# A change to a kernel

A Trainium2 kernel in raw Bass. Each change is traced through the code before it is run; then its result is given, and at the end why.

## The inputs

The reference program's inputs, by name, type and shape:

~~~text
x: float32 [32, 96, 48, 48]
L0_conv_in_proj_w: float32 [96, 96]
L0_conv_in_proj_b: float32 [96]
L0_conv_skip_w: float32 [1, 1, 5]
L0_conv_skip_b: float32 [1]
L0_conv_conv2d_w: float32 [96, 1, 3, 3]
L0_conv_conv2d_b: float32 [96]
L0_conv_local_w: float32 [96, 1, 3, 3]
L0_conv_local_b: float32 [96]
L0_conv_bn_gamma: float32 [96]
L0_conv_bn_beta: float32 [96]
L0_conv_x_proj_w: float32 [2, 38, 96]
L0_conv_dt_projs_w: float32 [2, 96, 6]
L0_conv_dt_projs_b: float32 [2, 96]
L0_conv_A_logs: float32 [192, 16]
L0_conv_Ds: float32 [192]
L0_conv_norm_gamma: float32 [96]
L0_conv_norm_beta: float32 [96]
L0_conv_out_proj_w: float32 [96, 96]
L0_conv_out_proj_b: float32 [96]
L0_ffn_W1: float32 [384, 96]
L0_ffn_b1: float32 [384]
L0_ffn_W2: float32 [96, 384]
L0_ffn_b2: float32 [96]
L1_conv_weight: float32 [96, 96, 3, 3]
L1_conv_bias: float32 [96]
L1_conv_offset_w: float32 [18, 96, 3, 3]
L1_conv_offset_b: float32 [18]
L1_conv_mask_w: float32 [9, 96, 3, 3]
L1_conv_mask_b: float32 [9]
L1_ffn_W1: float32 [384, 96]
L1_ffn_b1: float32 [384]
L1_ffn_W2: float32 [96, 384]
L1_ffn_b2: float32 [96]
~~~

## The kernel

This version passes the check below. Parts that the changes do not touch are left out, as marked.

~~~python
import numpy as np
import concourse.bass as bass
from concourse import mybir
from contextlib import ExitStack
F32 = mybir.dt.float32
BF16 = mybir.dt.bfloat16
F16 = mybir.dt.float16
FP8 = mybir.dt.float8e5
I32 = mybir.dt.int32
ALU = mybir.AluOpType
ACT = mybir.ActivationFunctionType
AX = mybir.AxisListType
IMAGES, C, H, W = 32, 96, 48, 48
L = H * W
PH, PW = H + 2, W + 2
CH = 8 * W
NCH = L // CH
P = 128
NT = L // P
K, N, DTR = 2, 16, 6
SC = 2 * CH
NSC = L // SC
HID = 4 * C
NHID = HID // P
TAPS = 9
# ... lines 26 to 59 left out
def build_program(nc, I, out, B=IMAGES):
    with ExitStack() as top:
        def sbt(ctx, name, shape, dt=F32):
            return ctx.enter_context(nc.sbuf_tensor(name, shape, dt))
        def sems(ctx, *names):
            got = {n: ctx.enter_context(nc.semaphore(n)) for n in names}
            return got
        ps = top.enter_context(nc.psum_tensor("ps", [P, 8, 512], F32))
        sorted_dram = nc.dram_tensor("sorted_rows", [L, C], F32, kind="Internal").ap()
        yrows_dram = nc.dram_tensor("scan_rows", [L, C], F32, kind="Internal").ap()
        local_dram = nc.dram_tensor("local_all", [B, C, L], F32, kind="Internal").ap()
        c_dram = nc.dram_tensor("c_rows", [2, N, SC], F32, kind="Internal").ap()
        mamba_dram = nc.dram_tensor("mamba_all", [B, C, L], F32, kind="Internal").ap()
        tables = [nc.dram_tensor(f"corners_{i}", [PH * PW, CORNERS * C], F32, kind="Internal").ap() for i in range(2)]
        sb = lambda name, shape, dt=F32: sbt(top, name, shape, dt)
        ident = sb("ident", [P, P])
        centring = sb("centring", [C, C])
        mean = sb("mean", [C, C])
        eps6 = sb("eps6", [P, 1])
# ... lines 79 to 88 left out
        zsum = sb("zsum", [C, B])
# ... lines 90 to 99 left out
        w_conv = first("w_conv", [C + 1, TAPS, C])
        w_local = first("w_local", [C, TAPS, C])
        a_neg = first("a_neg", [P, K, NG, CG])
        before = first("before", [P, P])
        ones = first("ones", [P, P])
        COL = {n: i for i, n in enumerate(
            ["conv_b", "local_b", "bn_g", "bn_b", "dt_b0", "dt_b1", "ds0", "ds1", "n_g", "n_b", "out_b", "skip_b",
             "def_b", "ds"])}
        col = {n: cols[:, i:i + 1] for n, i in COL.items()}
# ... lines 109 to 111 left out
        def clear(own, dma_sems):
            nc.all_engine_barrier()
            with nc.Block() as block:
                @block.sync
                def _(sp):
# ... lines 117 to 119 left out
                def _(pe):
# ... lines 121 to 123 left out
                def _(act):
# ... lines 125 to 127 left out
                def _(dve):
# ... lines 129 to 131 left out
                def _(pool):
# ... lines 133 to 136 left out
        with ExitStack() as ctx:
# ... lines 138 to 157 left out
            with nc.Block() as block:
                @block.sync
                def _(sp):
# ... lines 161 to 166 left out
                def _(pe):
# ... lines 168 to 176 left out
                def _(act):
# ... lines 178 to 195 left out
                def _(dve):
# ... lines 197 to 210 left out
                    dve.tensor_tensor(col["ds"], col["ds0"], col["ds1"], ALU.add)
# ... lines 212 to 217 left out
                        dve.tensor_copy(b1q[i][:], b1h[i][:])
                        dve.tensor_copy(b2q[i][:], b2h[i][:])
# ... lines 220 to 227 stand in the diff
                     "s_abs", "s_exp", "s_one", "s_err", "s_soft", "s_log", "s_relu", "s_sum", "s_dtx",
                     *[f"s_dtr{g}" for g in range(CG)], *[f"s_dxr{g}" for g in range(CG)],
# ... lines 230 to 236 stand in the diff
                           w_local=w_local, w_bc=w_bc, w_dt=w_dt, pick=pick, sel=sel, col=col, a_neg=a_neg, eps5=eps5,
                           eps6=eps6, zsum=zsum, stats=stats)
            dram = dict(x=I["x"], sorted=sorted_dram, yrows=yrows_dram, local=local_dram,
                        mamba=mamba_dram, c=c_dram)
            with ExitStack() as ctx:
                F = sems(top, "f_border")
                with nc.Block() as block:
                    @block.sync
                    def _(sp):
# ... lines 246 to 248 left out
                    def _(dve):
# ... lines 250 to 267 left out
        with ExitStack() as ctx:
# ... lines 269 to 275 left out
            with nc.Block() as block:
                @block.vector
                def _(dve):
# ... lines 279 to 297 left out
                def _(act):
# ... lines 299 to 305 left out
                def _(pe):
# ... lines 307 to 310 left out
        with ExitStack() as loop:
# ... lines 312 to 326 left out
            with ExitStack() as ctx:
                Z = sems(top, "z_set", "z_done")
                zero_rows = sbt(ctx, "zero_rows", [PH, CORNERS * C])
                with nc.Block() as block:
                    @block.vector
                    def _(dve):
# ... lines 333 to 338 left out
                    def _(sp):
# ... lines 340 to 356 left out
            dram = dict(x=I["x"], local=local_dram, mamba=mamba_dram, tables=tables, out=out)
# ... lines 358 to 368 left out
Q = K * NSC
NG, CG = 4, 3
GS = C // CG
ROUND = NG * CG
STEPS = Q * ROUND
# ... lines 374 to 410 stand in the diff
        xs=b("xs", [C, L]), y=b("y", [C, L]),
# ... lines 412 to 418 stand in the diff
    TPS = SC // P
# ... lines 420 to 429 stand in the diff
    third = lambda c: slice(c * SC, (c + 1) * SC)
    flat = ps[:].rearrange("p b c -> p (b c)")
    def wide(first, parts, n=SC):
        return flat[0:parts, first * 512:first * 512 + n]
# ... lines 434 to 441 left out
    def along(ap, k):
        return ap if k == 0 else ap[:, ::-1]
    def kept(s):
        return (s // ROUND) % NSC < NSC - 1
    def kept_until(s):
        return sum(kept(w) for w in range(s + 1))
# ... lines 448 to 459 stand in the diff
        for kind, at in (("back", back_at), ("eback", eback_at), ("seq", seq_at), ("dt", dt_at), ("bc", bc_at)):
            order_of_use += [(kind, at[s])] if s in at else []
        order_of_use += [("step", s)] if Sc else []
    use = {key: i for i, key in enumerate(order_of_use)}
    def bank_of(key):
        return 2 + 2 * (use[key] % 2)
# ... lines 466 to 471 left out
    def sub_chunk(u, start, length, count=NCH):
        v = u - start
        return (v // length, v % length) if 0 <= v < length * count else (None, None)
    with nc.Block() as block:
        @block.sync
        def _(sp):
# ... lines 478 to 510 left out
                sp.dma_start(dram["yrows"].rearrange("(t p) c -> p t c", p=P)[:, tiles],
                             srows[:, tiles]).then_inc(S["s_ystored"], 16)
# ... lines 513 to 515 left out
            for s in range(STEPS):
# ... lines 517 to 520 left out
                if s - 2 in bc_at:
                    store_c(bc_at[s - 2])
                if s in spread_at:
                    spread_steps(spread_at[s])
# ... lines 525 to 541 stand in the diff
                for g in range(CG):
                    sp.wait_ge(S[f"s_dtr{g}"], 16 * NG * len(rounds))
                    sp.wait_ge(S[f"s_dxr{g}"], 16 * NG * len(rounds))
        @block.tensor
        def _(pe):
# ... lines 547 to 570 left out
            def sequence(i):
                wait_free(pe, ("seq", i))
# ... lines 573 to 586 stand in the diff
                q, ng, cg = cut(s)
                if s % ROUND == 0 and q >= 1:
                    pe.wait_ge(S["s_lo"], before(q) + 1)
                wait_free(pe, ("step", s))
# ... lines 591 to 594 left out
            def add_state(v):
                q, ng, cg = cut(v)
                pe.wait_ge(S["s_weighted"], v + 1)
                if v % ROUND == 0 and q:
                    pe.wait_ge(S["s_y"], q)
                for a, b in pieces:
                    m = pe.matmul(wide(BY, C)[:, a:b], Wt["sel"][:, cg, :], hc[:, v % HC, a:b],
# ... lines 602 to 647 stand in the diff
                    else:
                        pe.wait_ge(S["o_sim"], c)
                    for t in range(TPC):
# ... lines 651 to 657 stand in the diff
                    pe.wait_ge(S["o_cmp"], t + 1)
                    m = pe.matmul(ps[:, BS, t:t + 1], M["tie"][:, t % 2, :], M["one"][:], start=(t == 0),
                                  stop=(t == NT - 1), skip_group_check=True)
                    for b in range(t + 1, NT):
                        m = pe.matmul(ps[:, BS, b:b + 1], M["cmp"][:, t % 2, b * P:(b + 1) * P], M["one"][:],
                                      start=False, stop=False, skip_group_check=True)
                    m.then_inc(S["o_ranked"], 1)
# ... lines 665 to 676 stand in the diff
                    if part == LPARTS - 2:
                        m.then_inc(S["o_lconv"], 1)
            for s in range(STEPS):
# ... lines 680 to 687 left out
                if s in bc_at:
                    inputs_of(bc_at[s])
                if Sc:
                    replicate(s)
# ... lines 692 to 699 stand in the diff
            if Sc:
                for v in range(STEPS - LAG, STEPS):
                    add_state(v)
        @block.scalar
        def _(act):
            act.preload_act_table_set("natural_log_exp_and_others")
            steps = [0]
            def magnitude(q):
                i = before(q)
                bias = col[f"dt_b{direction(q)[0]}"]
# ... lines 710 to 740 left out
            def lower(q):
                act.wait_ge(S["s_r2"], before(q) + 1)
                act.activation(bq[64:96, q % 2, :], rest[64:96, :], ACT.Copy).then_inc(S["s_lo"], 1)
            def rows_of(i):
                c = backs[i][1]
                act.wait_ge(S["s_yturned"], i + 1)
                if O and not (E and i == 0):
                    act.wait_ge(S["o_dist"], 1)
                at = wide(bank_of(("back", i)), P, 1024)
                act.activation(srows[:, TPS * c:TPS * c + 5, :], at[:, 0:5 * C].rearrange("p (a b) -> p a b", b=C),
                               ACT.Copy)
                act.activation(srows[:, TPS * c + 5, :], at[:, 512:512 + C], ACT.Copy).then_inc(S["s_yrows"], 1)
# ... lines 753 to 758 left out
            def decays(s):
                q, ng, cg = cut(s)
                if ng == 0 and q >= 1:
                    act.wait_ge(S[f"s_dtr{cg}"], 16 * NG * (before(q) + 1))
                if s >= 3:
                    act.wait_ge(S["s_scanned"], s - 2)
                act.activation(decay[:, s % 3, :], dtr[:, q % 2, cg, :], ACT.Exp,
                               scale=Wt["a_neg"][:, direction(q)[0], ng, cg:cg + 1]).then_inc(S["s_decay"], 1)
            def keep(v):
# ... lines 768 to 823 stand in the diff
                if c is not None and part == LPARTS - 1:
                    act.wait_ge(S["o_lconv"], c + 1)
# ... lines 826 to 828 left out
                    act.activation(M["local"][:, c % 2, :], ps[0:C, BV, 0:CH], ACT.Identity,
                                   bias=col["local_b"]).then_inc(S["o_local"], 1)
                c, part = sub_chunk(s, LOCAL + LPARTS, LPARTS)
                if c is not None and part == 0:
                    act.wait_ge(S["o_local"], c + 1)
                    if c >= 1:
                        act.wait_ge(S["o_stored"], 16 * c)
                    act.dma_start(dram["local"][o_image][:, chunk(c)], M["local"][:, c % 2, :]).then_inc(S["o_stored"], 16)
            def end(s):
# ... lines 838 to 844 stand in the diff
                    step(act.activation(M["inv_y"][:], M["inv_y"][:], ACT.Exp, scale=-0.5))
                    act.activation(M["sq_y"][:], M["inv_y"][:], ACT.Square).then_inc(S["e_root"], 1)
# ... lines 847 to 865 stand in the diff
                    if s >= 1 and kept(s - 1):
                        keep(s - 1)
                if s in dt_at:
                    magnitude(dt_at[s])
                if s - 2 in dt_at:
                    logarithm(dt_at[s - 2])
                if s in bc_at:
# ... lines 873 to 880 stand in the diff
                    sequence(seq_at[s])
# ... lines 882 to 889 stand in the diff
        @block.vector
        def _(dve):
            def rounding(q):
                dve.wait_ge(S["s_one"], before(q) + 1)
                dve.scalar_tensor_tensor(out=mag[:], in0=one_e[:], scalar=-1.0, in1=mag[:],
                                         op0=ALU.add, op1=ALU.subtract).then_inc(S["s_err"], 1)
# ... lines 896 to 903 left out
            def drives(s):
                q, ng, cg = cut(s)
                if ng == 0 and q >= 1:
                    dve.wait_ge(S[f"s_dxr{cg}"], 16 * NG * (before(q) + 1))
                dve.wait_ge(S["s_breps"], s + 1)
                drive = wide(bank_of(("step", s)), P)
                dve.tensor_tensor(drive, dxr[:, q % 2, cg, :], drive, ALU.mult).then_inc(S["s_drive"], 1)
            def recurrence(v):
                q, ng, cg = cut(v)
# ... lines 913 to 927 stand in the diff
                dve.wait_ge(S["s_added"], ROUND * (q + 1))
                part = span(q)
                if q < NSC:
                    if E and q == 0:
                        dve.wait_ge(S["s_yturned"], 1)
                    dve.scalar_tensor_tensor(out=y[:, part], in0=xs[:, part], scalar=col["ds"],
                                             in1=wide(BY, C), op0=ALU.mult, op1=ALU.add).then_inc(S["s_y"], 1)
                else:
                    dve.wait_ge(S["s_y"], q)
                    dve.tensor_tensor(y[:, part], y[:, part], wide(BY, C), ALU.add).then_inc(S["s_y"], 1)
            steps = [0]
            def step(m):
                steps[0] += 1
# ... lines 941 to 998 stand in the diff
            def local_conv(s):
                c, part = sub_chunk(s, LOCAL + LPARTS, LPARTS)
                if c is not None and part == 1:
                    dve.wait_ge(S["o_local"], c + 1)
                    dve.bn_stats(Wt["stats"][:, bass.ds(o_image * NCH + c, 1), :].rearrange("p a b -> p (a b)"),
                                 M["local"][:, c % 2, :]).then_inc(S["o_stats"], 1)
            def end(s):
                n = s - E_NORM
                var_y, inv_y, sq_y, root_y = (M[name] for name in ("var_y", "inv_y", "sq_y", "root_y"))
                if n == 1:
                    dve.wait_ge(S["e_sq"], 1)
                    dve.tensor_reduce(var_y[:], unit[:, 0:NT, :], AX.X, ALU.add).then_inc(S["e_var"], 1)
# ... lines 1011 to 1016 left out
            for s in range(STEPS):
# ... lines 1018 to 1021 left out
                if s - 1 in dt_at:
                    rounding(dt_at[s - 1])
                if s in bc_at:
# ... lines 1025 to 1038 stand in the diff
                if Sc:
                    recurrence(s)
            if Sc:
                take_sum(Q - 1)
        @block.gpsimd
        def _(pool):
# ... lines 1045 to 1048 left out
            def step_sizes(q):
                pool.wait_ge(S["s_relu"], before(q) + 1)
                pool.wait_ge(S["s_soft"], before(q) + 1)
                pool.tensor_tensor(rel[:], rel[:], mag[:], ALU.add).then_inc(S["s_sum"], 1)
            def step_inputs(q):
                pool.wait_ge(S["s_sum"], before(q) + 1)
                pool.tensor_tensor(mag[:], rel[:], xs[:, span(q)], ALU.mult).then_inc(S["s_dtx"], 1)
# ... lines 1056 to 1068 stand in the diff
                        pool.wait_ge(S["o_rows"], NCH)
# ... lines 1070 to 1082 stand in the diff
                if Sc:
                    g = s // CG
                    if s % CG == 0:
                        pool.wait_ge(S[f"s_crep{g % CRING}"], 16 * NG * (g // CRING + 1))
# ... lines 1087 to 1096 stand in the diff
                    step_sizes(dt_at[s - 4])
                if s - 5 in dt_at:
                    step_inputs(dt_at[s - 5])
# ... lines 1100 to 1107 stand in the diff
                pool.wait_ge(S["o_scatter"], 16 * NT)
SUBS = 4
# ... lines 1110 to 1131 left out
def pass_two(nc, ps, S, M, Wt, dram, parity, d_image, c_image, load):
# ... lines 1133 to 1137 left out
    BM, BN, BV, BH, BT, BW = 0, 1, 2, 3, 5, 7
    col, ident = Wt["col"], Wt["ident"]
    part = lambda c: slice(c * CH, (c + 1) * CH)
# ... lines 1141 to 1165 left out
    def positions(dve, first, last):
        def step(m):
            done[0] += 1
            m.then_inc(S["p_index"], 1)
            dve.wait_ge(S["p_index"], done[0])
# ... lines 1171 to 1183 left out
        step(dve.scalar_tensor_tensor(out=up[:, 0], in0=fl[:, 0], scalar=float(PW), in1=fl[:, 1],
                                      op0=ALU.mult, op1=ALU.add))
# ... lines 1186 to 1193 left out
    with nc.Block() as block:
        @block.sync
        def _(sp):
# ... lines 1197 to 1221 left out
        def _(pool):
# ... lines 1223 to 1243 left out
        def _(pe):
# ... lines 1245 to 1563 left out
    ds = g[z + "Ds"].reshape(K, C)
# ... lines 1565 to 1582 left out
def kernel(**inputs):
# ... lines 1584 to 1587 left out
    I = {k: nc.dram_tensor(f"in_{k}", v.shape, mybir.dt.from_np(v.dtype), kind="ExternalInput").ap()
# ... lines 1589 to 1593 left out
~~~

## The check

Each version is built for the chip and then run in the instruction-level simulator with its race detector on. The run must end, and the outputs must be finite and agree with the reference within bounds. A version can fail by a data race, a semaphore race, a deadlock, NaN or inf, wrong values, a read of memory that it has not written, or a refusal by the build. The simulator fills memory that was never written with NaN and refuses most reads of bytes that still belong to an earlier tile.

## Change 1, to the kernel above

~~~diff
--- before.py
+++ after.py
@@ -220,8 +220,8 @@
             nc.all_engine_barrier()
         with ExitStack() as loop:
             M = pass_one_memory(sbt, loop)
-            S = sems(loop, "n_x", "n_ctr", "n_sq", "n_var", "n_inv", "n_xn", "a_step", "v_step", "o_conv", "o_silu",
-                     "o_padded", "o_turned", "o_rows", "o_centre", "o_rowsq", "o_len", "o_root", "o_diff",
+            S = sems(loop, "n_x", "n_ctr", "n_sq", "n_var", "n_inv", "n_xn", "n_conv", "n_silu", "a_step", "v_step",
+                     "o_turned", "o_rows", "o_centre", "o_rowsq", "o_len", "o_root", "o_diff",
                      "o_diffsq", "o_dist", "o_rep", "o_sim", "o_cmp", "o_ranked", "o_lconv", "o_local", "o_stats",
                      "o_stored", "o_rank", "o_scatter",
                      "s_rows", "s_turned", "s_xs", "s_bc", "s_dt", "s_hi", "s_cq", "s_cstored", "s_r1", "s_mid", "s_r2", "s_lo",
@@ -230,7 +230,7 @@
                      *[f"s_crep{i}" for i in range(CRING)],
                      "s_breps", "s_decay", "s_carried", "s_drive", "s_scanned", "s_weighted",
                      "s_added", "s_y", "s_yturned", "s_yrows", "s_ystored",
-                     "e_gather", "e_sq", "e_var", "e_root", "e_inv", "e_norm", "e_back", "e_out", "e_saved", "r_kept")
+                     "e_gather", "e_sq", "e_var", "e_root", "e_inv", "e_norm", "e_back", "e_out", "e_saved0", "e_saved1", "r_kept")
             dma = [S["o_scatter"], S["e_gather"]]
             own = [s for s in S.values() if s not in dma]
             weights = dict(ident=ident, centring=centring, mean=mean, ones=ones, before=before, w_conv=w_conv,
@@ -374,37 +374,35 @@
 HC = 4
 CRING = 3
 LAG = 3
-E_TURN = 2
+HR = 4
+E_TURN = 1
 E_GATHER = 5
 GATHERS = 2
-E_NORM = E_GATHER + NT // GATHERS + 1
-E_BACK = E_NORM + 7
-O_TURN = 2 * NCH + 1
-O_DIST = O_TURN + NCH
-O_REP = O_DIST + 8
-O_CMP = O_REP + NCH + 1
+E_NORM = 16
+E_BACK = (22, 23, 24)
+O_DIST = NCH
+O_REP = O_DIST + 9
+O_CMP = 26
 O_RANK = O_CMP + NT + 1
-SCATTERS = 3
-O_END = O_RANK + 1 + NT // SCATTERS
-LOCAL = 20
-LTAPS = 3
-LPARTS = TAPS // LTAPS + 1
-LOAD_X = 22
-LOAD_ROWS = 53
-SEQ = (55, 59, 63)
-NORM = 48
+SCATTERS = 2
+LOCAL = 0
+LTAPS = 2
+LPARTS = (TAPS + LTAPS - 1) // LTAPS + 1
+LOAD_X = 9
+LOAD_ROWS = 57
+SEQ = (60, 64, 66)
+NORM = 46
+CONV = NORM + 6
 CEN_TILE = NT
-def places_of(s):
-    until = lambda s: min(s, O_CMP) + max(0, 3 * (s - O_CMP) // 2)
-    return range(until(s), min(until(s + 1), O_END) if s < STEPS - 1 else O_END)
+DT_AT = (2, 14, 25, 34, 44, 61)
+BC_AT = (3, 16, 27, 38, 51, 63)
 def pass_one_memory(sbt, ctx):
     b = lambda name, shape, dt=F32: sbt(ctx, name, shape, dt)
     return dict(
         x=b("x_in", [C, L]), xn=b("xnp", [P, PH, PW]), xpad=b("xcp", [C, PH, PW]), sim=b("sim", [P, L]),
         rows=b("rows", [P, NT + 1, C]), unit=b("unit", [P, NT + 1, C]), cmp=b("cmp", [P, 2, L], BF16),
-        tie=b("tie", [P, 2, P], BF16), one=b("one", [P, 1], BF16), squares=b("squares", [C, CH]),
-        inv=b("inv", [C, CH]), newton=b("newton", [C, CH]), local=b("local_c", [C, 2, CH]), eout=b("eout", [C, SC]),
-        rlen=b("rlen", [P, NT + 1]), flag=b("flag", [P, NT + 1]), dist=b("dist", [P, NT]),
+        tie=b("tie", [P, 2, P], BF16), one=b("one", [P, 1], BF16), work=b("work", [C, 3, CH]), local=b("local_c", [C, 2, CH]), eout=b("eout", [C, SC]),
+        zpart=b("zpart", [C, NCH]), rlen=b("rlen", [P, NT + 1]), flag=b("flag", [P, NT + 1]), dist=b("dist", [P, NT]),
         not_after=b("not_after", [P, NT]), var_y=b("var_y", [P, NT]),
         inv_y=b("inv_y", [P, NT]), sq_y=b("sq_y", [P, NT]), root_y=b("root_y", [P, NT]),
         rank_o=b("rank_o", [P, NT], I32), rank_s=b("rank_s", [P, NT], I32), rank_e=b("rank_e", [P, NT], I32),
@@ -412,7 +410,7 @@
         mag=b("mag", [C, SC]), one_e=b("one_e", [C, SC]), rel=b("rel", [C, SC]), rest=b("rest", [C, SC]),
         bq=b("bq", [C, 2, SC], BF16), cq=b("cq", [2 * N, SC]),
         dtr=b("dtr", [P, 2, CG, SC]), dxr=b("dxr", [P, 2, CG, SC]), crep=b("crep", [P, CRING, SC]),
-        decay=b("decay", [P, 3, SC]), h=b("h", [P, 3, SC]), hc=b("hc", [P, HC, SC]), carry=b("carry", [P, 2, ROUND]))
+        decay=b("decay", [P, 3, SC]), h=b("h", [P, HR, SC]), hc=b("hc", [P, HC, SC]), carry=b("carry", [P, 2, ROUND]))
 def pass_one(nc, ps, S, M, Wt, dram, e_image, s_image, o_image, n_image):
     E, Sc, O, Nx = e_image is not None, s_image is not None, o_image is not None, n_image is not None
     TPC = CH // P
@@ -420,10 +418,12 @@
     BY, BS, BV = 0, 6, 7
     col, ident = Wt["col"], Wt["ident"]
     x, xn, xpad, sim, rows, unit = (M[n] for n in ("x", "xn", "xpad", "sim", "rows", "unit"))
-    inv, newton, squares = M["inv"], M["newton"], M["squares"]
+    inv, newton, squares = (M["work"][:, i, :] for i in range(3))
+    eout = (M["eout"][:], M["work"][:, 0:2, :].rearrange("p a b -> p (a b)"))
     xs, y, bq, cq, carry = (M[n] for n in ("xs", "y", "bq", "cq", "carry"))
     srows = unit[:, 0:NT, :]
-    tiles_of = sim[:, 0:NT * C].rearrange("p (t c) -> p t c", c=C)
+    ordered = sim[:, 0:NT * C].rearrange("p (t c) -> p t c", c=C)
+    ended = M["cmp"][:].rearrange("p a l -> p (a l)").bitcast(F32)[:, 0:NT * C].rearrange("p (t c) -> p t c", c=C)
     mag, one_e, rel, rest = M["mag"], M["one_e"], M["rel"], M["rest"]
     dtr, dxr, crep, decay, h, hc = (M[n] for n in ("dtr", "dxr", "crep", "decay", "h", "hc"))
     chunk = lambda c: slice(c * CH, (c + 1) * CH)
@@ -448,12 +448,12 @@
     rounds = [q for q in range(1, Q) if Sc] + [Q] * O
     def before(q):
         return rounds.index(q)
-    dt_at = {max(1, ROUND * (q - 2) + 9): q for q in rounds}
-    bc_at = {ROUND * (q - 1) + (3 if q < Q else 1): q for q in rounds}
-    spread_at = {max(6, ROUND * (q - 1) + 2): q for q in rounds}
+    dt_at = {DT_AT[q - 1]: q for q in rounds}
+    bc_at = {BC_AT[q - 1]: q for q in rounds}
+    spread_at = {max(DT_AT[q - 1] + 5, ROUND * (q - 1) + 1): q for q in rounds}
     backs = [(E_TURN, 0)] * E + [(ROUND * (q + 1) + 8, direction(q)[1]) for q in range(NSC, Q - 1) if Sc]
     back_at = {s: i for i, (s, _) in enumerate(backs)}
-    eback_at = {E_BACK + 2 * i: i for i in range(NSC) if E}
+    eback_at = {s: i for i, s in enumerate(E_BACK) if E}
     seq_at = {s: i for i, s in enumerate(SEQ) if O}
     order_of_use = []
     for s in range(STEPS):
@@ -525,17 +525,17 @@
                 if Nx and s == LOAD_X:
                     if O:
                         sp.wait_ge(S["o_turned"], NCH)
-                        sp.wait_ge(S["o_padded"], NCH)
                         sp.wait_ge(S["o_centre"], 1)
                     sp.dma_start(x[:], dram["x"][n_image]).then_inc(S["n_x"], 16)
                 if O and s == LOAD_ROWS:
                     sp.wait_ge(S["o_scatter"], 16 * NT)
                     sp.wait_ge(S["o_cmp"], NT)
-                    sp.dma_start(tiles_of, dram["sorted"].rearrange("(t p) c -> p t c", p=P)).then_inc(S["s_rows"], 16)
+                    sp.dma_start(ordered, dram["sorted"].rearrange("(t p) c -> p t c", p=P)).then_inc(S["s_rows"], 16)
             if backs:
                 sp.wait_ge(S["s_ystored"], 16 * len(backs))
             if E:
-                sp.wait_ge(S["e_saved"], 16 * NSC)
+                sp.wait_ge(S["e_saved0"], 32)
+                sp.wait_ge(S["e_saved1"], 16)
             if O:
                 sp.wait_ge(S["o_stored"], 16 * NCH)
                 sp.wait_ge(S["s_cstored"], 16 * len(rounds))
@@ -573,14 +573,14 @@
                 if i == 0:
                     pe.wait_ge(S["s_rows"], 16)
                 for t in range(TPS):
-                    m = pe.transpose(wide(bank_of(("seq", i)), C)[:, t * P:(t + 1) * P], tiles_of[:, TPS * i + t, :],
+                    m = pe.transpose(wide(bank_of(("seq", i)), C)[:, t * P:(t + 1) * P], ordered[:, TPS * i + t, :],
                                      ident[:])
                 m.then_inc(S["s_turned"], 1)
             def end_back(i):
                 pe.wait_ge(S["e_norm"], i + 1)
                 wait_free(pe, ("eback", i))
                 for t in range(TPS):
-                    m = pe.transpose(wide(bank_of(("eback", i)), C)[:, t * P:(t + 1) * P], tiles_of[:, TPS * i + t, :],
+                    m = pe.transpose(wide(bank_of(("eback", i)), C)[:, t * P:(t + 1) * P], ended[:, TPS * i + t, :],
                                      ident[:])
                 m.then_inc(S["e_back"], 1)
             def replicate(s):
@@ -602,46 +602,48 @@
                                   start=(v % ROUND == 0), stop=(v % ROUND == ROUND - 1))
                 m.then_inc(S["s_added"], 1)
             def normalise(s):
-                c, part = sub_chunk(s, NORM, 2)
+                c, part = sub_chunk(s, NORM, 3)
                 if c is not None and part == 0:
                     if c == 0:
                         pe.wait_ge(S["n_x"], 16)
+                        if E:
+                            pe.wait_ge(S["e_saved1"], 16)
                         if O:
                             pe.wait_ge(S["o_rank"], 1)
-                            pe.wait_ge(S["o_local"], NCH)
                     else:
                         pe.wait_ge(S["n_xn"], c)
                     pe.matmul(ps[0:C, BS, 0:CH], Wt["centring"][:], x[:, chunk(c)],
                               start=True, stop=True).then_inc(S["n_ctr"], 1)
                 if c is not None and part == 1:
                     pe.wait_ge(S["n_sq"], c + 1)
-                    pe.matmul(ps[0:C, BV, 0:CH], Wt["mean"][:], squares[:], start=True, stop=True).then_inc(S["n_var"], 1)
-            def order(u):
-                c, part = sub_chunk(u, 0, 2)
+                    pe.matmul(ps[0:C, BS, 0:CH], Wt["mean"][:], squares, start=True, stop=True).then_inc(S["n_var"], 1)
+                c, part = sub_chunk(s, CONV, 3)
                 if c is not None:
-                    if part == 0 and c >= 2:
-                        pe.wait_ge(S["o_silu"], c - 1)
-                    for t in range(5 * part, min(5 * part + 5, TAPS)):
-                        m = pe.matmul(ps[0:C, BS + c % 2, 0:CH], Wt["w_conv"][:, t, :],
+                    if part == 0:
+                        pe.wait_ge(S["n_xn"], min(c + 2, NCH))
+                        if c >= 1:
+                            pe.wait_ge(S["n_silu"], c)
+                        elif O:
+                            pe.wait_ge(S["o_local"], NCH)
+                    for t in range(3 * part, 3 * part + 3):
+                        m = pe.matmul(ps[0:C, BV, 0:CH], Wt["w_conv"][:, t, :],
                                       xn[0:C + 1, 8 * c + t // 3:8 * c + t // 3 + 8, t % 3:t % 3 + W],
                                       start=(t == 0), stop=(t == TAPS - 1))
-                    if part == 1:
-                        m.then_inc(S["o_conv"], 1)
-                g, _ = sub_chunk(u, O_TURN, 1)
-                if g is not None:
-                    if g == 0:
-                        pe.wait_ge(S["o_silu"], NCH)
-                    if g >= 2:
-                        pe.wait_ge(S["o_rows"], g - 1)
+                    if part == 2:
+                        m.then_inc(S["n_conv"], 1)
+            def order(s):
+                if s < NCH:
+                    if s >= 1:
+                        pe.wait_ge(S["o_rows"], s)
                     for t in range(TPC):
-                        m = pe.transpose(ps[:, BS + g % 2, t * C:(t + 1) * C],
-                                         x[:, chunk(g)][:, t * P:(t + 1) * P], ident[0:C, 0:C])
+                        m = pe.transpose(ps[:, BS, t * C:(t + 1) * C],
+                                         x[:, chunk(s)][:, t * P:(t + 1) * P], ident[0:C, 0:C])
                     m.then_inc(S["o_turned"], 1)
-                if u == O_DIST:
+                if s == O_DIST:
                     pe.wait_ge(S["o_rows"], NCH)
                     pe.matmul(ps[:, BS, 0:C], x[:, CENTRE:CENTRE + 1].to_broadcast([C, P]), ident[0:C, 0:C], start=True,
                               stop=True).then_inc(S["o_centre"], 1)
-                c, _ = sub_chunk(u, O_REP, 1)
+                c, _ = sub_chunk(s, O_REP, 1)
                 if c is not None:
                     if c == 0:
                         pe.wait_ge(S["o_dist"], 1)
@@ -651,7 +653,7 @@
                         m = pe.transpose(ps[:, BS, t * P:(t + 1) * P],
                                          M["dist"][:, TPC * c + t:TPC * c + t + 1].to_broadcast([P, P]), ident[:])
                     m.then_inc(S["o_rep"], 1)
-                t, _ = sub_chunk(u, O_CMP + 1, 1, NT)
+                t, _ = sub_chunk(s, O_CMP + 1, 1, NT)
                 if t is not None:
                     if t == 0:
                         pe.wait_ge(S["o_sim"], NCH)
@@ -665,12 +667,9 @@
             def local_conv(s):
                 c, part = sub_chunk(s, LOCAL, LPARTS)
                 if c is not None and part < LPARTS - 1:
-                    if s == LOCAL:
-                        pe.wait_ge(S["o_padded"], NCH)
-                        pe.wait_ge(S["o_rows"], NCH)
                     if part == 0 and c >= 1:
                         pe.wait_ge(S["o_local"], c)
-                    for t in range(LTAPS * part, LTAPS * part + LTAPS):
+                    for t in range(LTAPS * part, min(LTAPS * part + LTAPS, TAPS)):
                         m = pe.matmul(ps[0:C, BV, 0:CH], Wt["w_local"][:, t, :],
                                       xpad[:, 8 * c + t // 3:8 * c + t // 3 + 8, t % 3:t % 3 + W],
                                       start=(t == 0), stop=(t == TAPS - 1))
@@ -692,8 +691,7 @@
                     if s >= LAG:
                         add_state(s - LAG)
                 if O:
-                    for u in places_of(s):
-                        order(u)
+                    order(s)
                     local_conv(s)
                 if Nx:
                     normalise(s)
@@ -768,56 +766,54 @@
                 q = v // ROUND
                 last = SC - 1 if q < NSC else 0
                 act.wait_ge(S["s_scanned"], v + 1)
-                act.activation(carry[:, q % 2, v % ROUND:v % ROUND + 1], h[:, v % 3, last:last + 1],
+                act.activation(carry[:, q % 2, v % ROUND:v % ROUND + 1], h[:, v % HR, last:last + 1],
                                ACT.Copy).then_inc(S["s_carried"], 1)
             def step(m):
                 steps[0] += 1
                 m.then_inc(S["a_step"], 1)
                 act.wait_ge(S["a_step"], steps[0])
             def normalise(s):
-                c, part = sub_chunk(s, NORM, 2)
+                c, part = sub_chunk(s, NORM, 3)
                 if c is not None and part == 0:
                     act.wait_ge(S["n_ctr"], c + 1)
                     if c >= 1:
                         act.wait_ge(S["n_var"], c)
-                    act.activation(squares[:], ps[0:C, BS, 0:CH], ACT.Square).then_inc(S["n_sq"], 1)
+                    act.activation(squares, ps[0:C, BS, 0:CH], ACT.Square)
+                    act.activation(xn[0:C, 1 + 8 * c:9 + 8 * c, 1:1 + W],
+                                   ps[0:C, BS, 0:CH].rearrange("p (r x) -> p r x", x=W), ACT.Copy).then_inc(S["n_sq"], 1)
                 if c is not None and part == 1:
                     act.wait_ge(S["n_var"], c + 1)
                     if c >= 1:
                         act.wait_ge(S["n_xn"], c)
-                    step(act.activation(inv[:], ps[0:C, BV, 0:CH], ACT.Ln, bias=Wt["eps6"][0:C]))
-                    step(act.activation(inv[:], inv[:], ACT.Exp, scale=-0.5))
-                    act.activation(newton[:], inv[:], ACT.Square).then_inc(S["n_inv"], 1)
-            def order(u):
-                c, part = sub_chunk(u, 2, 2)
-                if c is not None and part == 0:
-                    act.wait_ge(S["o_conv"], c + 1)
-                    act.activation(x[:, chunk(c)], ps[0:C, BS + c % 2, 0:CH], ACT.Silu,
-                                   bias=col["conv_b"]).then_inc(S["o_silu"], 1)
-                g, _ = sub_chunk(u, O_TURN + 1, 1)
-                if g is not None:
-                    act.wait_ge(S["o_turned"], g + 1)
-                    act.activation(rows[:, TPC * g:TPC * (g + 1), :],
-                                   ps[:, BS + g % 2, 0:TPC * C].rearrange("p (a b) -> p a b", b=C),
+                    step(act.activation(inv, ps[0:C, BS, 0:CH], ACT.Ln, bias=Wt["eps6"][0:C]))
+                    step(act.activation(inv, inv, ACT.Exp, scale=-0.5))
+                    act.activation(newton, inv, ACT.Square).then_inc(S["n_inv"], 1)
+                c, part = sub_chunk(s, CONV, 3)
+                if c is not None and part == 2:
+                    act.wait_ge(S["n_conv"], c + 1)
+                    act.activation(x[:, chunk(c)], ps[0:C, BV, 0:CH], ACT.Silu, bias=col["conv_b"]).then_inc(S["n_silu"], 1)
+            def order(s):
+                if s < NCH:
+                    act.wait_ge(S["o_turned"], s + 1)
+                    act.activation(rows[:, TPC * s:TPC * (s + 1), :],
+                                   ps[:, BS, 0:TPC * C].rearrange("p (a b) -> p a b", b=C),
                                    ACT.Copy).then_inc(S["o_rows"], 1)
-                if u == O_DIST + 1:
+                if s == O_DIST + 1:
                     act.wait_ge(S["o_centre"], 1)
                     act.activation(rows[:, CEN_TILE, :], ps[:, BS, 0:C], ACT.Copy).then_inc(S["o_rows"], 1)
                     act.wait_ge(S["o_rows"], NCH + 1)
                     if E:
-                        act.wait_ge(S["e_var"], 1)
+                        act.wait_ge(S["s_ystored"], 16)
                     act.activation(unit[:], rows[:], ACT.Square).then_inc(S["o_rowsq"], 1)
-                if u == O_DIST + 3:
+                if s == O_DIST + 3:
                     act.wait_ge(S["o_len"], 1)
                     act.activation(M["rlen"][:], M["rlen"][:], ACT.Sqrt).then_inc(S["o_root"], 1)
-                if u == O_DIST + 5:
+                if s == O_DIST + 6:
                     act.wait_ge(S["o_diff"], 1)
                     act.activation(unit[:, 0:NT, :], unit[:, 0:NT, :], ACT.Square).then_inc(S["o_diffsq"], 1)
-                c, _ = sub_chunk(u, O_REP, 1)
+                c, _ = sub_chunk(s, O_REP, 1)
                 if c is not None:
                     act.wait_ge(S["o_rep"], c + 1)
-                    if E and c == 0:
-                        act.wait_ge(S["e_back"], NSC)
                     act.activation(sim[:, chunk(c)], ps[:, BS, 0:CH], ACT.Copy).then_inc(S["o_sim"], 1)
             def local_conv(s):
                 c, part = sub_chunk(s, LOCAL, LPARTS)
@@ -838,7 +834,9 @@
                 n = s - E_NORM
                 if n == 0:
                     act.wait_ge(S["e_gather"], 16 * NT)
-                    act.activation(unit[:, 0:NT, :], tiles_of, ACT.Square).then_inc(S["e_sq"], 1)
+                    if O:
+                        act.wait_ge(S["o_dist"], 1)
+                    act.activation(unit[:, 0:NT, :], ended, ACT.Square).then_inc(S["e_sq"], 1)
                 if n == 2:
                     act.wait_ge(S["e_var"], 1)
                     step(act.activation(M["inv_y"][:], M["var_y"][:], ACT.Ln, bias=Wt["eps5"][:], scale=1.0 / C))
@@ -847,19 +845,19 @@
                 if 4 <= n < 4 + NSC:
                     act.wait_ge(S["e_inv"], 1)
                     for t in range(TPS * (n - 4), TPS * (n - 3)):
-                        m = act.activation(tiles_of[:, t, :], tiles_of[:, t, :], ACT.Copy, scale=M["root_y"][:, t:t + 1])
+                        m = act.activation(ended[:, t, :], ended[:, t, :], ACT.Copy, scale=M["root_y"][:, t:t + 1])
                     m.then_inc(S["e_norm"], 1)
+                if s - 1 in eback_at:
+                    i = eback_at[s - 1]
+                    act.wait_ge(S["e_out"], i + 1)
+                    act.dma_start(dram["mamba"][e_image][:, third(i)], eout[i % 2]).then_inc(S[f"e_saved{i % 2}"], 16)
                 if s in eback_at:
                     i = eback_at[s]
                     act.wait_ge(S["e_back"], i + 1)
-                    if i >= 1:
-                        act.wait_ge(S["e_saved"], 16 * i)
-                    act.activation(M["eout"][:], wide(bank_of(("eback", i)), C), ACT.Identity,
+                    if i >= 2:
+                        act.wait_ge(S[f"e_saved{i % 2}"], 16 * (i // 2))
+                    act.activation(eout[i % 2], wide(bank_of(("eback", i)), C), ACT.Identity,
                                    bias=col["n_b"], scale=col["n_g"]).then_inc(S["e_out"], 1)
-                if s - 1 in eback_at:
-                    i = eback_at[s - 1]
-                    act.wait_ge(S["e_out"], i + 1)
-                    act.dma_start(dram["mamba"][e_image][:, third(i)], M["eout"][:]).then_inc(S["e_saved"], 16)
             for s in range(STEPS):
                 if Sc:
                     decays(s)
@@ -873,8 +871,8 @@
                     inputs(bc_at[s])
                 if s - 1 in bc_at:
                     middle(bc_at[s - 1])
-                if s - 3 in bc_at:
-                    lower(bc_at[s - 3])
+                if s - 5 in bc_at:
+                    lower(bc_at[s - 5])
                 if s in back_at:
                     rows_of(back_at[s])
                 if s in seq_at:
@@ -882,8 +880,7 @@
                 if E:
                     end(s)
                 if O:
-                    for u in places_of(s):
-                        order(u)
+                    order(s)
                     local_conv(s)
                 if Nx:
                     normalise(s)
@@ -913,15 +910,15 @@
                 k = direction(q)[0]
                 dve.wait_ge(S["s_decay"], v + 1)
                 dve.wait_ge(S["s_drive"], v + 1)
-                if v >= 3:
-                    dve.wait_ge(S["s_weighted"], v - 2)
-                    if kept_until(v - 3):
-                        dve.wait_ge(S["s_carried"], kept_until(v - 3))
+                if v >= HR:
+                    dve.wait_ge(S["s_weighted"], v - HR + 1)
+                    if kept_until(v - HR):
+                        dve.wait_ge(S["s_carried"], kept_until(v - HR))
                 first = 0.0
                 if q % NSC:
                     dve.wait_ge(S["s_carried"], kept_until(v - ROUND))
                     first = carry[:, (q - 1) % 2, v % ROUND:v % ROUND + 1]
-                dve.tensor_tensor_scan(along(h[:, v % 3, :], k), along(decay[:, v % 3, :], k),
+                dve.tensor_tensor_scan(along(h[:, v % HR, :], k), along(decay[:, v % 3, :], k),
                                        along(wide(bank_of(("step", v)), P), k), first,
                                        ALU.mult, ALU.add).then_inc(S["s_scanned"], 1)
             def take_sum(q):
@@ -941,58 +938,60 @@
                 m.then_inc(S["v_step"], 1)
                 dve.wait_ge(S["v_step"], steps[0])
             def normalise(s):
-                c, part = sub_chunk(s, NORM, 2)
-                if c is not None and part == 1:
+                c, part = sub_chunk(s, NORM, 3)
+                if c is not None and part == 2:
                     dve.wait_ge(S["n_inv"], c + 1)
-                    step(dve.scalar_tensor_tensor(out=newton[:], in0=ps[0:C, BV, 0:CH], scalar=1e-6, in1=newton[:],
+                    step(dve.scalar_tensor_tensor(out=newton, in0=ps[0:C, BS, 0:CH], scalar=1e-6, in1=newton,
                                                   op0=ALU.add, op1=ALU.mult))
-                    step(dve.scalar_tensor_tensor(out=newton[:], in0=newton[:], scalar=-3.0, in1=inv[:],
+                    step(dve.scalar_tensor_tensor(out=newton, in0=newton, scalar=-3.0, in1=inv,
                                                   op0=ALU.add, op1=ALU.mult))
-                    if O and c == 0:
-                        dve.wait_ge(S["o_conv"], NCH)
-                    rows_of = lambda ap: ap.rearrange("p (r x) -> p r x", x=W)
-                    dve.scalar_tensor_tensor(out=xn[0:C, 1 + 8 * c:9 + 8 * c, 1:1 + W], in0=rows_of(ps[0:C, BS, 0:CH]),
-                                             scalar=-0.5, in1=rows_of(newton[:]), op0=ALU.mult,
-                                             op1=ALU.mult).then_inc(S["n_xn"], 1)
-                if s == NORM + 2 * NCH + 1:
+                    centred = xn[0:C, 1 + 8 * c:9 + 8 * c, 1:1 + W]
+                    dve.scalar_tensor_tensor(out=centred, in0=centred, scalar=-0.5,
+                                             in1=newton.rearrange("p (r x) -> p r x", x=W), op0=ALU.mult,
+                                             op1=ALU.mult, accum_out=M["zpart"][:, c:c + 1]).then_inc(S["n_xn"], 1)
+                if s == NORM + 3 * NCH + 1:
                     dve.wait_ge(S["n_xn"], NCH)
-                    dve.tensor_reduce(Wt["zsum"][:, bass.ds(n_image, 1)], xn[0:C], AX.XY, ALU.add)
-            def order(u):
+                    dve.tensor_reduce(Wt["zsum"][:, bass.ds(n_image, 1)], M["zpart"][:], AX.X, ALU.add)
+            def order(s):
                 rlen, flag, dist = M["rlen"], M["flag"], M["dist"]
                 across = lambda ap: ap.unsqueeze(2).to_broadcast([P, ap.shape[1], C])
-                if u == O_DIST + 2:
+                if s == O_DIST + 2:
                     dve.wait_ge(S["o_rowsq"], 1)
                     dve.tensor_reduce(rlen[:], unit[:], AX.X, ALU.add).then_inc(S["o_len"], 1)
-                if u == O_DIST + 4:
+                if s == O_DIST + 4:
                     dve.wait_ge(S["o_root"], 1)
                     step(dve.tensor_scalar(rlen[:], rlen[:], 1e-12, None, ALU.max))
                     dve.tensor_scalar(flag[:], rlen[:], 1e-12, None, ALU.is_le)
                     step(dve.reciprocal(rlen[:], rlen[:]))
                     step(dve.tensor_tensor(unit[:], rows[:], across(rlen[:]), ALU.mult))
+                if s == O_DIST + 5:
                     dve.tensor_tensor(unit[:, 0:NT, :], unit[:, 0:NT, :],
                                       unit[:, CEN_TILE:CEN_TILE + 1, :].to_broadcast([P, NT, C]),
                                       ALU.subtract).then_inc(S["o_diff"], 1)
-                if u == O_DIST + 6:
+                if s == O_DIST + 7:
                     dve.wait_ge(S["o_diffsq"], 1)
                     step(dve.tensor_reduce(dist[:], unit[:, 0:NT, :], AX.X, ALU.add))
+                if s == O_DIST + 8:
                     step(dve.tensor_tensor(dist[:], dist[:], flag[:, 0:NT], ALU.add))
                     step(dve.tensor_scalar(flag[:, CEN_TILE:], flag[:, CEN_TILE:], -1.0, 1.0, ALU.mult, ALU.add))
                     dve.tensor_scalar(dist[:], dist[:], flag[:, CEN_TILE:], None, ALU.mult).then_inc(S["o_dist"], 1)
-                t, _ = sub_chunk(u, O_CMP, 1, NT)
+                t, _ = sub_chunk(s, O_CMP, 1, NT)
                 if t is not None:
                     cmp, tie = M["cmp"][:, t % 2, :], M["tie"][:, t % 2, :]
-                    s = dist[:, t:t + 1]
+                    value = dist[:, t:t + 1]
                     e = (t + 1) * P
                     if t == 0:
                         dve.wait_ge(S["o_dist"], 1)
                         dve.wait_ge(S["o_sim"], NCH)
+                        if E:
+                            dve.wait_ge(S["e_back"], NSC)
                     if t >= 2:
                         dve.wait_ge(S["o_ranked"], t - 1)
-                    dve.tensor_scalar(cmp[:, t * P:L], sim[:, t * P:L], s, float(t * P - L), ALU.is_ge, ALU.add,
+                    dve.tensor_scalar(cmp[:, t * P:L], sim[:, t * P:L], value, float(t * P - L), ALU.is_ge, ALU.add,
                                       accum_out=M["not_after"][:, t:t + 1])
-                    dve.scalar_tensor_tensor(out=tie, in0=sim[:, e - P:e], scalar=s, in1=Wt["before"][:],
+                    dve.scalar_tensor_tensor(out=tie, in0=sim[:, e - P:e], scalar=value, in1=Wt["before"][:],
                                              op0=ALU.is_equal, op1=ALU.mult).then_inc(S["o_cmp"], 1)
-                if u == O_RANK:
+                if s == O_RANK:
                     dve.wait_ge(S["o_ranked"], NT)
                     step(dve.tensor_tensor(M["rank_o"][:], ps[:, BS, 0:NT], M["not_after"][:], ALU.subtract))
                     dve.tensor_copy(M["rank_s"][:], M["rank_o"][:]).then_inc(S["o_rank"], 1)
@@ -1025,14 +1024,13 @@
                     remainder(bc_at[s])
                 if E:
                     end(s)
-                if Sc and s == E_BACK:
+                if Sc and s == E_NORM:
                     if E:
                         dve.wait_ge(S["e_gather"], 16 * NT)
                     dve.tensor_copy(M["rank_e"][:], M["rank_s"][:]).then_inc(S["r_kept"], 1)
                     dve.wait_ge(S["r_kept"], 1)
                 if O:
-                    for u in places_of(s):
-                        order(u)
+                    order(s)
                     local_conv(s)
                 if Nx:
                     normalise(s)
@@ -1056,13 +1054,8 @@
             def remainder_low(q):
                 pool.wait_ge(S["s_mid"], before(q) + 1)
                 pool.tensor_tensor(rest[:], rest[:], bq[:, q % 2, :], ALU.subtract).then_inc(S["s_r2"], 1)
-            def order(u):
-                c, part = sub_chunk(u, 3, 2)
-                if c is not None and part == 0:
-                    pool.wait_ge(S["o_silu"], c + 1)
-                    pool.tensor_copy(xpad[:, 1 + 8 * c:9 + 8 * c, 1:1 + W],
-                                     x[:, chunk(c)].rearrange("p (r x) -> p r x", x=W)).then_inc(S["o_padded"], 1)
-                g, _ = sub_chunk(u, O_RANK + 1, 1, NT // SCATTERS)
+            def order(s):
+                g, _ = sub_chunk(s, O_RANK + 1, 1, NT // SCATTERS)
                 if g is not None:
                     if g == 0:
                         pool.wait_ge(S["o_rank"], 1)
@@ -1070,13 +1063,21 @@
                     for t in range(SCATTERS * g, SCATTERS * (g + 1)):
                         pool.indirect_dma_start(dram["sorted"], bass.IndirectOffsetOnAxis(M["rank_o"][:, t:t + 1], 0),
                                                 rows[:, t, :], None).then_inc(S["o_scatter"], 16)
+            def pad(s):
+                c, part = sub_chunk(s, CONV + 3, 3)
+                if c is not None and part == 0:
+                    pool.wait_ge(S["n_silu"], c + 1)
+                    if O and c == 0:
+                        pool.wait_ge(S["o_lconv"], NCH)
+                    pool.tensor_copy(xpad[:, 1 + 8 * c:9 + 8 * c, 1:1 + W],
+                                     x[:, chunk(c)].rearrange("p (r x) -> p r x", x=W))
             def gather(s):
                 g, _ = sub_chunk(s, E_GATHER, 1, NT // GATHERS)
                 if g is not None:
                     if g == 0:
                         pool.wait_ge(S["s_ystored"], 16)
                     for t in range(GATHERS * g, GATHERS * (g + 1)):
-                        pool.indirect_dma_start(tiles_of[:, t, :], None, dram["yrows"],
+                        pool.indirect_dma_start(ended[:, t, :], None, dram["yrows"],
                                                 bass.IndirectOffsetOnAxis(M["rank_e"][:, t:t + 1], 0)
                                                 ).then_inc(S["e_gather"], 16)
             for s in range(STEPS):
@@ -1087,10 +1088,10 @@
                     pool.wait_ge(S["s_scanned"], s + 1)
                     if s >= HC:
                         pool.wait_ge(S["s_added"], s - HC + 1)
-                    pool.tensor_tensor(hc[:, s % HC, :], h[:, s % 3, :], crep[:, g % CRING, :],
+                    pool.tensor_tensor(hc[:, s % HC, :], h[:, s % HR, :], crep[:, g % CRING, :],
                                        ALU.mult).then_inc(S["s_weighted"], 1)
-                if s - 2 in bc_at:
-                    remainder_low(bc_at[s - 2])
+                if s - 3 in bc_at:
+                    remainder_low(bc_at[s - 3])
                 if s - 3 in dt_at:
                     softplus(dt_at[s - 3])
                 if s - 4 in dt_at:
@@ -1100,8 +1101,9 @@
                 if E:
                     gather(s)
                 if O:
-                    for u in places_of(s):
-                        order(u)
+                    order(s)
+                if Nx:
+                    pad(s)
             if E:
                 pool.wait_ge(S["e_gather"], 16 * NT)
             if O:
~~~

### Trace

1. Hunks in order.
 - Semaphores: o_conv, o_silu, o_padded, e_saved go; n_conv, n_silu, e_saved0, e_saved1 come (count unchanged).
 - Schedule: E_TURN 1, E_NORM 16, E_BACK (22,23,24), O_DIST 6, O_REP 15, O_CMP 26, O_RANK 45, LOCAL 0, LPARTS 6, NORM 46, CONV 52, DT_AT and BC_AT tables.
 - Memory: squares, inv and newton become `work`; `zpart` is new; h has 4 slots.
 - Views: `eout` is a pair, the second inside `work`; `ordered` in sim; `ended` in cmp.
 - dt/bc/spread/eback tables; SP waits.
 - PE: seq and end_back sources, normalise in BS, conv in BV, order, local_conv.
 - ACT: keep, normalise, order, end, lower at +5. DVE: recurrence, normalise, order, rank_e copy. Pool: `pad`, scatter, gather, ring, remainder_low at +3.

2. Numbers: L=2304, CH=384, NCH=6, NT=18, SC=768, NSC=3, Q=6, ROUND=12, STEPS=72. Normalise runs 46..63 and the zsum reduction is at 65. Conv runs 52..69, pad 55..70, scatter 46..54, local parts 0..35. All end before 72.

3. Is BS safe with one bank for turns? PE at s≥1 waits `o_rows` s, raised by ACT's copy out of BS. The centre matmul at 6 waits o_rows 6. ACT reads it at 7, and o_dist at 14 follows that read through rowsq, len, root, diff and diffsq; PE at 15 waits o_dist. Rank matmuls wait `o_sim` NCH. Normalise c=0 waits `o_rank` 1, raised after DVE read BS into rank_o. Ordered throughout.

4. Normalise in one bank, c=0: ctr to BS; ACT Square, then Copy to xn, whose n_sq is on the second. The Trainium skill's PSUM page calls the ScalarE queue strict FIFO, so the later increment follows the Square. PE then writes the variance into BS. ACT Ln reads it, DVE reads it after n_inv, and PE's ctr for c=1 waits `n_xn` 1. For c=5 the wait is n_xn 5. No two engines meet in the bank.

5. Does conv read rows not yet scaled? Conv c reads padded rows 8c..8c+9, which touch chunks c-1, c and c+1. It waits `min(c + 2, NCH)`: 2 at c=0, 5 at c=3, 6 at c=5. n_xn c+2 is issued by DVE at 51+3c, before PE's 52+3c. ACT by then writes only chunk c+2 or later. BV: c=0 waits `o_local` NCH when O, later c waits n_silu. Silu writes x chunk c after n_conv, itself after that chunk's ctr read. Closed.

6. zpart: six columns are written by accum_out, and the reduction waits n_xn 6. Borders were zeros, so the sum is the same, provided accum_out adds; the Trainium skill does not give that reduction for this instruction. op1 is already used by in1 here, so a plain sum is the natural reading. The in-place operand has identical patterns in and out.

7. `pad` carries no increment. Its readers are PE's local_conv at step 0 and the x load of the next pass. The removed o_padded waits must be replaced by the end of the pass; the per-pass reset's lines are left out, but `clear` begins with `nc.all_engine_barrier()`. Against this pass's local convolution, `pool.wait_ge(S["o_lconv"], NCH)` protects xpad. The x load at 9 waits o_turned 6 and o_centre 1, the two readers in the pass.

8. `ended` over cmp: 9216 bytes hold 18·96·4 = 6912. Gathers land at 5..13; DVE's first cmp write at 26 waits `e_back` NSC, the last reader. sim no longer carries E data, so dropping the e_back wait before o_sim is sound. The sorted load at 57 waits o_cmp 18 and o_scatter 288.

9. unit: rows_of at 1 writes srows; ACT's Square at 7 waits `s_ystored` 16, so the DMA has read them. At 16 the E Square waits `o_dist`, the last O reader. ACT waits e_var at 18 before anything later overwrites unit. The rank_e copy at 16 waits e_gather 288.

10. eout: at 22 slot 0 is written; at 23 store 0, slot 1 written; at 24 store 1, then `e_saved0` 16 before slot 0; at 25 store 2. Totals are 32 and 16, as SP waits. Slot 1 aliases inv and newton, whose first writer comes after n_ctr, and PE waits `e_saved1` 16 before that. squares is the third row, outside it.

11. h ring: v=4 waits weighted 1, v=71 waits 68, and kept_until(v-4) covers the carry copy. Writer, scan, pool and keep all use HR. Decay still has 3 slots, and its wait is unchanged.

12. Tables: spreads fall at 7, 19, 30, 39, 49, 66, each with step_inputs on pool in the same step; dtr slots end at 11, 23, 35, 47, 59, before them. Needed by 12, 24, 36, 48, 60: met. s_lo arrives at 8, 21, 32, 43, 56, 68, before the round starts. seq at 60 precedes dt at 61. Does any step wait forward? PE 22 waits e_norm 1 from ACT 20; PE 23 may wait e_out 1 from ACT 22. No cycle.

13. store_c now issues at 5, 18, 29, 40, 53, 65; the second was 17. If SP loads crep for group 8 at step 18 ahead of that store, it would stall for ever. The load's step is in left-out lines (517-520), so this cannot be decided and is not counted as a finding.

14. Ranking: a local loop would need 9 taps: parts of 2,2,2,2,1, with `min` bounding the last and the increment at part 4; right. Space: h adds 3072 bytes and zpart 24, the rest cancels; weight tensors are partly left out, so no total is formed.

15. No fault follows from the printed lines. The riskiest new access is the gather into cmp's bytes, closed by `dve.wait_ge(S["e_back"], NSC)`; the main doubt is the order of the crep loads against store_c at 18. The forecast is that the version passes.

Verdict before the run: it passes the check (chance of passing: 70 in 100).

### Result

The version passed the check. It also gave the right result on a Trainium2 chip.

## Why change 1 passed

A near version failed with a semaphore race:

~~~text
SemaphoreRace: Activation (I-6242) waits for semaphore $186 e_saved >= 16, which can be met by Activation (I-6222) (incremented it to 16) and also by Activation (I-6239) (incremented it to 32): on hardware the wait may pass after either.
~~~

From that version to this one:

~~~diff
--- before.py
+++ after.py
@@ -231,5 +231,5 @@
                      "s_breps", "s_decay", "s_carried", "s_drive", "s_scanned", "s_weighted",
                      "s_added", "s_y", "s_yturned", "s_yrows", "s_ystored",
-                     "e_gather", "e_sq", "e_var", "e_root", "e_inv", "e_norm", "e_back", "e_out", "e_saved", "r_kept")
+                     "e_gather", "e_sq", "e_var", "e_root", "e_inv", "e_norm", "e_back", "e_out", "e_saved0", "e_saved1", "r_kept")
             dma = [S["o_scatter"], S["e_gather"]]
             own = [s for s in S.values() if s not in dma]
@@ -535,5 +535,6 @@
                 sp.wait_ge(S["s_ystored"], 16 * len(backs))
             if E:
-                sp.wait_ge(S["e_saved"], 16 * NSC)
+                sp.wait_ge(S["e_saved0"], 32)
+                sp.wait_ge(S["e_saved1"], 16)
             if O:
                 sp.wait_ge(S["o_stored"], 16 * NCH)
@@ -607,5 +608,5 @@
                         pe.wait_ge(S["n_x"], 16)
                         if E:
-                            pe.wait_ge(S["e_saved"], 16 * NSC)
+                            pe.wait_ge(S["e_saved1"], 16)
                         if O:
                             pe.wait_ge(S["o_rank"], 1)
@@ -850,10 +851,10 @@
                     i = eback_at[s - 1]
                     act.wait_ge(S["e_out"], i + 1)
-                    act.dma_start(dram["mamba"][e_image][:, third(i)], eout[i % 2]).then_inc(S["e_saved"], 16)
+                    act.dma_start(dram["mamba"][e_image][:, third(i)], eout[i % 2]).then_inc(S[f"e_saved{i % 2}"], 16)
                 if s in eback_at:
                     i = eback_at[s]
                     act.wait_ge(S["e_back"], i + 1)
                     if i >= 2:
-                        act.wait_ge(S["e_saved"], 16 * (i - 1))
+                        act.wait_ge(S[f"e_saved{i % 2}"], 16 * (i // 2))
                     act.activation(eout[i % 2], wide(bank_of(("eback", i)), C), ACT.Identity,
                                    bias=col["n_b"], scale=col["n_g"]).then_inc(S["e_out"], 1)
~~~

The place that could break is the two-slot `eout`. At step 24 ACT issues store 1. It then waits before the `i == 2` activation overwrites slot 0, which store 0 may still be reading.

In the near version both stores raised `e_saved`, and the wait was `16 * (i - 1)`, which is 16. The message names that wait: I-6242 can be met by I-6222 (to 16) or I-6239 (to 32). The message does not print their source lines, but in the printed code only the `eout` stores raise `e_saved`, and 16 and 32 are the values of the first two, so they are stores 0 and 1. The rule is in the message. The Trainium skill's DMA page says the same of two DMAs in flight on one semaphore: the later one's early engine completions can fill the count, so each in-flight slot needs its own.

Here the store increments `S[f"e_saved{i % 2}"]` and the wait is `16 * (i // 2)`, 16 on `e_saved0`. Only store 0 can have raised that by step 24, because store 2 is issued at 25. Final counts are 32 and 16, as SP waits. PE's `e_saved1` wait guards `inv` and `newton`, which alias slot 1.

The kernel before the change kept one store in flight: one buffer, with `e_saved` waited to `16 * i` before each overwrite. What the near version does on a chip was not run.

The trace in hindsight. Step 10 decided it: it lists the slot order at 22 to 25, the wait on `e_saved0` and the totals 32 and 16. It does not say why two semaphores are needed, so the near version's fault is not named, and step 15 puts the main risk elsewhere.

Step 7 wrongly calls the x load a reader of what `pad` writes: the load overwrites the `x` that `pad` reads, so it too must come after `pad`.

Step 6 rested on a guess that `accum_out` adds, and on zero borders set in left-out lines. Step 7 rested on `clear` being called between passes, in left-out lines. Step 13 left open a hang between the `crep` loads and `store_c` at 18. The pass settles these for the run checked: no hang, right sums, and no race reported on `xpad`.

To carry over. When a staging buffer goes from one slot to two and its DMA stores can overlap, check that, for each overwrite's wait, every increment that the wait does not count is ordered after the wait or after the increments that it counts. One semaphore per slot gives that here.
